# Starting every cross-engine signal semaphore one step up and shifting all signal waits to match

A Trainium2 kernel in raw Bass, reviewed for correctness before it was run.

## The reference

~~~python
import numpy as np
import jax
import jax.numpy as jnp
def _softmax(x, axis=-1):
    return jax.nn.softmax(x, axis=axis)
def _gelu(x):
    return jax.nn.gelu(x, approximate=True)
def _silu(x):
    return jax.nn.silu(x)
def _sigmoid(x):
    return jax.nn.sigmoid(x)
def _layernorm(x, axis=-1, eps=1e-05):
    m = jnp.mean(x, axis=axis, keepdims=True)
    v = jnp.var(x, axis=axis, keepdims=True)
    return (x - m) / jnp.sqrt(v + eps)
def _scatter_add(tgt, idx, src, axis=0):
    return tgt.at[idx].add(src)
def _segment_sum(src, seg, n):
    return jax.ops.segment_sum(src, seg, n)
kernel_name = 'mk_audio_tower_d2_tok_audfeat1024_r4_0070eb'
def setup_inputs(seed: int=0):
    np.random.seed(seed)
    _w = jnp.asarray
    def _rec_inputs():
        import jax
        import jax.numpy as jnp
        _rk = jax.random.key(seed)
        x = -0.000125008 + 0.999885 * jax.random.normal(jax.random.fold_in(_rk, 1), (16, 250, 256), jnp.float32)
        return x
    x = _rec_inputs()
    def _L0_tok_setup():
        import jax, jax.numpy as jnp
        import numpy as np
        H = 32
        DECAY = 0.9
        key = jax.random.key(seed)
        ks = jax.random.split(key, 6)
        B, T, D = (8, 1024, 256)
        x = jax.random.normal(ks[0], (B, T, D), dtype=jnp.float32)
        s = 1.0 / np.sqrt(D)
        Wv = jax.random.normal(ks[1], (D, D), dtype=jnp.float32) * s
        bv = jax.random.normal(ks[2], (D,), dtype=jnp.float32) * s
        Wo = jax.random.normal(ks[3], (D, D), dtype=jnp.float32) * s
        bo = jax.random.normal(ks[4], (D,), dtype=jnp.float32) * s
        w = jnp.asarray(DECAY ** np.arange(H), dtype=jnp.float32)
        decay_w = w / jnp.sum(w)
        return {'x': x, 'Wv': Wv, 'bv': bv, 'Wo': Wo, 'bo': bo, 'decay_w': decay_w}
    _L0_tok_all = _L0_tok_setup()
    _L0_tok_in = {k: v for k, v in _L0_tok_all.items() if k in ('Wv', 'bv', 'Wo', 'bo', 'decay_w')}
    del _L0_tok_all
    def _L0_attn_setup():
        import math
        import jax, jax.numpy as jnp
        import numpy as np
        N_HEAD = 16
        STEP_DIM = 4
        def _make_mask(T):
            m = jnp.tril(jnp.ones((T, T), dtype=jnp.float32))
            cols = jnp.arange(T)
            keep_col = cols % STEP_DIM != STEP_DIM - 1
            return m * keep_col[None, :].astype(jnp.float32)
        key = jax.random.key(seed)
        ks = jax.random.split(key, 9)
        B, T, C = (2, 512, 256)
        s = 1.0 / math.sqrt(C)
        return {'x': jax.random.normal(ks[0], (B, T, C), dtype=jnp.float32), 'Wq': jax.random.normal(ks[1], (C, C), dtype=jnp.float32) * s, 'bq': jnp.zeros((C,), dtype=jnp.float32), 'Wk': jax.random.normal(ks[2], (C, C), dtype=jnp.float32) * s, 'bk': jnp.zeros((C,), dtype=jnp.float32), 'Wv': jax.random.normal(ks[3], (C, C), dtype=jnp.float32) * s, 'bv': jnp.zeros((C,), dtype=jnp.float32), 'Wp': jax.random.normal(ks[4], (C, C), dtype=jnp.float32) * s, 'bp': jnp.zeros((C,), dtype=jnp.float32)}
    _L0_attn_all = _L0_attn_setup()
    _L0_attn_in = {k: v for k, v in _L0_attn_all.items() if k in ('Wq', 'bq', 'Wk', 'bk', 'Wv', 'bv', 'Wp', 'bp')}
    del _L0_attn_all
    def _L0_ffn_setup():
        import jax, jax.numpy as jnp
        import numpy as np
        EXP_W, MAN_W = (4, 3)
        EXP_MAC, MAN_MAC = (5, 10)
        B, S, D = (8, 512, 256)
        H = 4 * D
        def float_quantize(x, exp, man):
            bias = 2 ** (exp - 1) - 1
            min_exp = 1 - bias
            max_val = (2.0 - 2.0 ** (-man)) * 2.0 ** bias
            ax = jnp.abs(x)
            e = jnp.floor(jnp.log2(jnp.where(ax > 0, ax, 1.0)))
            e = jnp.maximum(e, float(min_exp))
            scale = jnp.exp2(e - man)
            q = jnp.round(x / scale) * scale
            q = jnp.where(jnp.abs(q) > max_val, jnp.sign(x) * jnp.inf, q)
            return jnp.where(ax == 0, x, q)
        key = jax.random.key(seed)
        k = jax.random.split(key, 5)
        return {'x': jax.random.normal(k[0], (B, S, D), dtype=jnp.float32), 'w1': jax.random.normal(k[1], (H, D), dtype=jnp.float32) * 0.02, 'b1': jax.random.normal(k[2], (H,), dtype=jnp.float32) * 0.02, 'w2': jax.random.normal(k[3], (D, H), dtype=jnp.float32) * 0.02, 'b2': jax.random.normal(k[4], (D,), dtype=jnp.float32) * 0.02}
    _L0_ffn_all = _L0_ffn_setup()
    _L0_ffn_in = {k: v for k, v in _L0_ffn_all.items() if k in ('w1', 'b1', 'w2', 'b2')}
    del _L0_ffn_all
    def _L1_attn_setup():
        import jax, jax.numpy as jnp
        import numpy as np
        NUM_HEADS = 16
        def _heads(t, B, N, H, hd):
            return t.reshape(B, N, H, hd).transpose(0, 2, 1, 3)
        key = jax.random.key(seed)
        ks = jax.random.split(key, 9)
        B, N, D = (2, 512, 256)
        w = 0.02
        return {'x': jax.random.normal(ks[0], (B, N, D), dtype=jnp.float32), 'wq': jax.random.normal(ks[1], (D, D), dtype=jnp.float32) * w, 'bq': jax.random.normal(ks[2], (D,), dtype=jnp.float32) * w, 'wk': jax.random.normal(ks[3], (D, D), dtype=jnp.float32) * w, 'bk': jax.random.normal(ks[4], (D,), dtype=jnp.float32) * w, 'wv': jax.random.normal(ks[5], (D, D), dtype=jnp.float32) * w, 'bv': jax.random.normal(ks[6], (D,), dtype=jnp.float32) * w, 'wo': jax.random.normal(ks[7], (D, D), dtype=jnp.float32) * w, 'bo': jax.random.normal(ks[8], (D,), dtype=jnp.float32) * w}
    _L1_attn_all = _L1_attn_setup()
    _L1_attn_in = {k: v for k, v in _L1_attn_all.items() if k in ('wq', 'bq', 'wk', 'bk', 'wv', 'bv', 'wo', 'bo')}
    del _L1_attn_all
    def _L1_ffn_setup():
        import jax, jax.numpy as jnp
        import numpy as np
        EXPERT_NUM = 8
        CAPACITY = 100
        key = jax.random.key(seed)
        k1, k2, k3 = jax.random.split(key, 3)
        B, S, H, E = (8, 512, 256, EXPERT_NUM)
        x = jax.random.normal(k1, (B, S, H), dtype=jnp.float32)
        w_gate = jax.random.normal(k2, (H, E), dtype=jnp.float32) * 0.02
        w_expert = jax.random.normal(k3, (H, H), dtype=jnp.float32) * 0.02
        b_expert = jnp.zeros((H,), dtype=jnp.float32)
        return {'x': x, 'w_gate': w_gate, 'w_expert': w_expert, 'b_expert': b_expert}
    _L1_ffn_all = _L1_ffn_setup()
    _L1_ffn_in = {k: v for k, v in _L1_ffn_all.items() if k in ('w_gate', 'w_expert', 'b_expert')}
    del _L1_ffn_all
    return {'x': x, 'L0_tok_Wv': _L0_tok_in['Wv'], 'L0_tok_bv': _L0_tok_in['bv'], 'L0_tok_Wo': _L0_tok_in['Wo'], 'L0_tok_bo': _L0_tok_in['bo'], 'L0_tok_decay_w': _L0_tok_in['decay_w'], 'L0_attn_Wq': _L0_attn_in['Wq'], 'L0_attn_bq': _L0_attn_in['bq'], 'L0_attn_Wk': _L0_attn_in['Wk'], 'L0_attn_bk': _L0_attn_in['bk'], 'L0_attn_Wv': _L0_attn_in['Wv'], 'L0_attn_bv': _L0_attn_in['bv'], 'L0_attn_Wp': _L0_attn_in['Wp'], 'L0_attn_bp': _L0_attn_in['bp'], 'L0_ffn_w1': _L0_ffn_in['w1'], 'L0_ffn_b1': _L0_ffn_in['b1'], 'L0_ffn_w2': _L0_ffn_in['w2'], 'L0_ffn_b2': _L0_ffn_in['b2'], 'L1_attn_wq': _L1_attn_in['wq'], 'L1_attn_bq': _L1_attn_in['bq'], 'L1_attn_wk': _L1_attn_in['wk'], 'L1_attn_bk': _L1_attn_in['bk'], 'L1_attn_wv': _L1_attn_in['wv'], 'L1_attn_bv': _L1_attn_in['bv'], 'L1_attn_wo': _L1_attn_in['wo'], 'L1_attn_bo': _L1_attn_in['bo'], 'L1_ffn_w_gate': _L1_ffn_in['w_gate'], 'L1_ffn_w_expert': _L1_ffn_in['w_expert'], 'L1_ffn_b_expert': _L1_ffn_in['b_expert']}
def reference(x, L0_tok_Wv, L0_tok_bv, L0_tok_Wo, L0_tok_bo, L0_tok_decay_w, L0_attn_Wq, L0_attn_bq, L0_attn_Wk, L0_attn_bk, L0_attn_Wv, L0_attn_bv, L0_attn_Wp, L0_attn_bp, L0_ffn_w1, L0_ffn_b1, L0_ffn_w2, L0_ffn_b2, L1_attn_wq, L1_attn_bq, L1_attn_wk, L1_attn_bk, L1_attn_wv, L1_attn_bv, L1_attn_wo, L1_attn_bo, L1_ffn_w_gate, L1_ffn_w_expert, L1_ffn_b_expert):
    import jax
    import jax.numpy as jnp
    def _L0_tok_ref(x, Wv, bv, Wo, bo, decay_w):
        import jax, jax.numpy as jnp
        import numpy as np
        H = 32
        DECAY = 0.9
        B, T, D = x.shape
        Hlen = decay_w.shape[0]
        x_pad = jnp.pad(x, ((0, 0), (Hlen, 0), (0, 0)))
        kernel = jnp.broadcast_to(decay_w[:, None, None], (Hlen, 1, D))
        s = jax.lax.conv_general_dilated(x_pad, kernel, window_strides=(1,), padding='VALID', dimension_numbers=('NWC', 'WIO', 'NWC'), feature_group_count=D)
        attended = s @ Wv.T + bv * jnp.sum(decay_w)
        return attended @ Wo.T + bo
    def _L0_attn_ref(x, Wq, bq, Wk, bk, Wv, bv, Wp, bp):
        import math
        import jax, jax.numpy as jnp
        import numpy as np
        N_HEAD = 16
        STEP_DIM = 4
        def _make_mask(T):
            m = jnp.tril(jnp.ones((T, T), dtype=jnp.float32))
            cols = jnp.arange(T)
            keep_col = cols % STEP_DIM != STEP_DIM - 1
            return m * keep_col[None, :].astype(jnp.float32)
        B, T, C = x.shape
        H = N_HEAD
        D = C // H
        def heads(y):
            return y.reshape(B, T, H, D).transpose(0, 2, 1, 3)
        q = heads(x @ Wq + bq)
        k = heads(x @ Wk + bk)
        v = heads(x @ Wv + bv)
        att = jnp.einsum('bhtd,bhsd->bhts', q, k) * (1.0 / math.sqrt(D))
        mask = _make_mask(T)
        att = jnp.where(mask[None, None, :, :] == 0, -jnp.inf, att)
        att = jax.nn.softmax(att, axis=-1)
        y = jnp.einsum('bhts,bhsd->bhtd', att, v)
        y = y.transpose(0, 2, 1, 3).reshape(B, T, C)
        return y @ Wp + bp
    def _L0_ffn_ref(x, w1, b1, w2, b2):
        import jax, jax.numpy as jnp
        import numpy as np
        EXP_W, MAN_W = (4, 3)
        EXP_MAC, MAN_MAC = (5, 10)
        B, S, D = (8, 512, 256)
        H = 4 * D
        def float_quantize(x, exp, man):
            bias = 2 ** (exp - 1) - 1
            min_exp = 1 - bias
            max_val = (2.0 - 2.0 ** (-man)) * 2.0 ** bias
            ax = jnp.abs(x)
            e = jnp.floor(jnp.log2(jnp.where(ax > 0, ax, 1.0)))
            e = jnp.maximum(e, float(min_exp))
            scale = jnp.exp2(e - man)
            q = jnp.round(x / scale) * scale
            q = jnp.where(jnp.abs(q) > max_val, jnp.sign(x) * jnp.inf, q)
            return jnp.where(ax == 0, x, q)
        h = jax.nn.relu(jnp.einsum('bsd,hd->bsh', x, w1) + b1)
        hq = float_quantize(h, EXP_W, MAN_W)
        wq = float_quantize(w2, EXP_W, MAN_W)
        bq = float_quantize(b2, EXP_MAC, MAN_MAC)
        out = jnp.einsum('bsh,dh->bsd', hq, wq) + bq
        out = float_quantize(out, EXP_MAC, MAN_MAC)
        return out
    def _L1_attn_ref(x, wq, bq, wk, bk, wv, bv, wo, bo):
        import jax, jax.numpy as jnp
        import numpy as np
        NUM_HEADS = 16
        def _heads(t, B, N, H, hd):
            return t.reshape(B, N, H, hd).transpose(0, 2, 1, 3)
        B, N, D = x.shape
        H = NUM_HEADS
        hd = D // H
        q = _heads(x @ wq.T + bq, B, N, H, hd)
        k = _heads(x @ wk.T + bk, B, N, H, hd)
        v = _heads(x @ wv.T + bv, B, N, H, hd)
        q2 = jnp.sum(q * q, axis=-1)
        k2 = jnp.sum(k * k, axis=-1)
        qk = jnp.einsum('bhid,bhjd->bhij', q, k)
        d2 = jnp.maximum(q2[..., :, None] + k2[..., None, :] - 2.0 * qk, 1e-12)
        attn = jax.nn.softmax(-jnp.sqrt(d2), axis=-1)
        out = jnp.einsum('bhij,bhjd->bhid', attn, v)
        out = out.transpose(0, 2, 1, 3).reshape(B, N, D)
        return out @ wo.T + bo
    def _L1_ffn_ref(x, w_gate, w_expert, b_expert):
        import jax, jax.numpy as jnp
        import numpy as np
        EXPERT_NUM = 8
        CAPACITY = 100
        B, S, H = x.shape
        E, C = (EXPERT_NUM, CAPACITY)
        hs = x.reshape(-1, H)
        logits = hs @ w_gate
        probs = jax.nn.softmax(logits, axis=1)
        best = jnp.argmax(probs, axis=1)
        mask = jax.nn.one_hot(best, E, dtype=jnp.int32)
        gate = jnp.sum(probs * mask.astype(probs.dtype), axis=1)
        locations = jnp.cumsum(mask, axis=0) - 1
        mask = mask * (locations < C).astype(jnp.int32)
        loc_sum = jnp.sum(locations * mask, axis=1)
        new_gates = gate[:, None] * mask.astype(probs.dtype)
        loc_oh = jax.nn.one_hot(loc_sum, C, dtype=probs.dtype)
        combine = new_gates[:, :, None] * loc_oh[:, None, :]
        dispatch = (combine != 0).astype(hs.dtype)
        dispatched = jnp.einsum('tec,th->ech', dispatch, hs).reshape(E * C, H)
        expert_out = dispatched @ w_expert + b_expert
        combined = combine.reshape(-1, E * C) @ expert_out
        return combined.reshape(B, S, H)
    h = _L0_tok_ref(x, L0_tok_Wv, L0_tok_bv, L0_tok_Wo, L0_tok_bo, L0_tok_decay_w)
    h = h + _L0_attn_ref(_layernorm(h, axis=-1), L0_attn_Wq, L0_attn_bq, L0_attn_Wk, L0_attn_bk, L0_attn_Wv, L0_attn_bv, L0_attn_Wp, L0_attn_bp)
    h = h + _L0_ffn_ref(_layernorm(h, axis=-1), L0_ffn_w1, L0_ffn_b1, L0_ffn_w2, L0_ffn_b2)
    h = h + _L1_attn_ref(_layernorm(h, axis=-1), L1_attn_wq, L1_attn_bq, L1_attn_wk, L1_attn_bk, L1_attn_wv, L1_attn_bv, L1_attn_wo, L1_attn_bo)
    h = h + _L1_ffn_ref(_layernorm(h, axis=-1), L1_ffn_w_gate, L1_ffn_w_expert, L1_ffn_b_expert)
    return h
_drawn_inputs = setup_inputs
def setup_inputs(seed=0):
    import zlib
    import numpy as np
    out = dict(_drawn_inputs(seed))
    spreads = {'L0_attn_bq': (0.0, 0.268),
     'L0_attn_bk': (0.0, 2.0),
     'L0_attn_bv': (0.0, 0.1),
     'L0_attn_bp': (0.0, 0.1),
     'L1_ffn_b_expert': (0.0, 0.8)}
    factors = {'L0_ffn_b1': 5.109,
     'L1_attn_wq': 8.0,
     'L1_attn_bq': 178.345,
     'L1_attn_wk': 8.0,
     'L1_attn_bk': 200.0,
     'L1_attn_bv': 7.491,
     'L1_attn_bo': 2.67,
     'L1_ffn_w_gate': 3.22}
    for name, (base, spread) in spreads.items():
        noise = np.random.default_rng([zlib.crc32(name.encode()), seed]).standard_normal(out[name].shape)
        drawn = base * np.exp(spread * noise) if base else spread * noise
        out[name] = jnp.asarray(drawn.astype(out[name].dtype))
    for name, factor in factors.items():
        out[name] = (out[name] * factor).astype(out[name].dtype)
    return out
~~~

## The kernel before

This version passed the check below.

Parts that the change does not touch are left out, as marked.

~~~python
from contextlib import ExitStack
import concourse.bass as bass
from concourse import mybir
ALU = mybir.AluOpType
ACT = mybir.ActivationFunctionType
AX = mybir.AxisListType
F32 = mybir.dt.float32
F16 = mybir.dt.float16
BF16 = mybir.dt.bfloat16
F8 = mybir.dt.float8e4
P = 128
B = 16
TIN = 250
T = TIN + 1
TP = 256
T1 = T - P
D = 256
NH = 16
HD = D // NH
HPH = P // HD
HID = 4 * D
NE = 8
TAPS = 32
CAP = 100.0
EPS = 1e-5
GUARD = 1e-12
ROWM = 3 * HD
MSCALE = 256.0
NSCALE = 16.0
BIG = 60000.0
NEG = -1e30
FIRST = ["tok_s", "tok_h", "f_t", "f_qkv", "f_a0", "f_a1", "f_a2", "f_a3", "f_m",
         "f_b0", "f_b1", "f_b2", "f_b3", "f_b4", "f_n", "f_o", "f_t2", "ff_a0", "ff_a1", "ff_a2",
         "ff_a3", "ff_b"]
SECOND = ["g_t", "g_qkv", "g_sq", "g_a0", "g_a1", "g_a2", "g_a3", "g_m", "g_b0", "g_b1", "g_b2",
          "g_b3", "g_b4", "g_b5", "g_b6", "g_b7", "g_b8", "g_b9", "g_n", "g_o", "g_t2", "moe", "route"]
BOTH = ["g_t", "tok_s", "g_qkv", "tok_h", "g_sq", "f_t", "f_qkv", "g_a0", "f_a0", "g_a1", "f_a1",
        "g_a2", "f_a2", "g_a3", "f_a3", "g_m", "f_m", "g_b0", "f_b0", "g_b1", "f_b1", "g_b2",
        "f_b2", "g_b3", "f_b3", "g_b4", "f_b4", "g_b5", "f_n", "g_b6", "f_o", "g_b7", "f_t2",
        "g_b8", "ff_a0", "g_b9", "ff_a1", "g_n", "ff_a2", "g_o", "ff_a3", "g_t2", "moe",
        "ff_b", "route"]
assert sorted(BOTH) == sorted(FIRST + SECOND)
GENERAL = {"tok_s": 1, "tok_h": 1, "f_t": 1, "f_qkv": 3, "f_m": 1, "f_n": 3, "f_o": 1, "f_t2": 1,
           "ff_a0": 1, "ff_a1": 1, "ff_a2": 1, "ff_a3": 1, "ff_b": 1,
           "g_t": 1, "g_qkv": 3, "g_sq": 1, "g_m": 1, "g_n": 3, "g_o": 1, "g_t2": 1, "moe": 2,
           "route": 1}
SCORES = {**{f"f_a{g}": 3 for g in range(4)}, **{f"f_b{g}": 4 for g in range(4)},
          **{f"g_a{g}": 4 for g in range(4)}, **{f"g_b{g}": 2 for g in range(8)}}
VALUES = {**{f"f_b{g}": 1 for g in range(1, 5)}, **{f"g_b{g}": 1 for g in (3, 5, 7, 9)}}
class Count:
    def __init__(self, const, per=0, turn=None):
        self.const, self.per, self.turn = const, per, turn
    def plus(self, n):
        return Count(self.const + n, self.per, self.turn)
    def wait(self, eng, sem):
        if self.per == 0:
            if self.const > 0:
                eng.wait_ge(sem, self.const)
        else:
            eng.wait_ge(sem, self.turn * self.per + self.const)
class Signal:
    def __init__(self, sem, per, by=1):
        self.sem, self.per, self.by = sem, per, by
    def inc(self, ins):
        return ins.then_inc(self.sem, self.by)
    def wait(self, eng, b, n=None):
        n = self.per if n is None else n
        Count(b.const * self.per * self.by + n * self.by, b.per * self.per * self.by, b.turn).wait(eng, self.sem)
    def wait_before(self, eng, b):
        self.wait(eng, b, 0)
class Banks:
    def __init__(self, tiles, full, uses):
        self.tiles, self.full, self.readers = tiles, full, {}
        self.place, self.users = {}, {}
        for seg, order in (("first", FIRST), ("loop", BOTH), ("last", SECOND)):
            users = self.users[seg] = [[] for _ in tiles]
            turns = [(stage, k) for stage in order for k in range(uses.get(stage, 0))]
            for at, turn in enumerate(turns):
                self.place[seg, turn] = (at % len(tiles), len(users[at % len(tiles)]))
                users[at % len(tiles)].append(turn)
    def take(self, pe, seg, stage, k, it):
        i, n = self.place[seg, (stage, k)]
        if n > 0:
            before = self.users[seg][i][n - 1]
            signal, count = self.readers[before]
            signal.wait(pe, sequence(seg, before[0], it), count)
        elif seg != "first":
            before = self.users["loop"][i][-1]
            signal, _ = self.readers[before]
            last = sequence("loop", before[0], it).plus(-1)
            signal.wait(pe, last if seg == "loop" else Count(last.const + B - 1))
            if seg == "loop":
                self.readers[self.users["first"][i][-1]][0].wait(pe, Count(0, 1, it))
        return self.tiles[i], self.full[i]
    def read(self, eng, seg, stage, k, it):
        i, n = self.place[seg, (stage, k)]
        first, loop = len(self.users["first"][i]), len(self.users["loop"][i])
        turns = {"first": Count(n + 1), "loop": Count(first + n + 1, loop, it),
                 "last": Count(first + (B - 1) * loop + n + 1)}[seg]
        turns.wait(eng, self.full[i])
        return self.tiles[i]
def sequence(seg, stage, it):
    if seg == "first":
        return Count(0)
    if seg == "last":
        return Count(B - 1)
    return Count(0, 1, it) if stage in SECOND else Count(1, 1, it)
def build(nc, x, conv, wts, out):
    with ExitStack() as ctx:
        def sb(name, shape, dt=F32):
            return ctx.enter_context(nc.sbuf_tensor(name, shape, dt))
        def sem(name):
            return ctx.enter_context(nc.semaphore(name))
        def signal(name, per, by=1):
            return Signal(sem(name), per, by)
        banks = [ctx.enter_context(nc.psum_tensor(f"bank{i}", [P, 512], F32)) for i in range(8)]
        gen = Banks(banks[0:3], [sem(f"general_full{i}") for i in range(3)], GENERAL)
        sco = Banks(banks[3:7], [sem(f"scores_full{i}") for i in range(4)], SCORES)
        val = Banks(banks[7:8], [sem("values_full")], VALUES)
        wc = sb("wc", [P, 2, D])
        toep = sb("toep", [P, 2, TP])
        wf = {n: sb(f"wf_{n}", [P, 2, D]) for n in "qkvo"}
        wg = {n: sb(f"wg_{n}", [P, 2, D]) for n in "qkvo"}
        w1 = sb("w1", [P, 2, HID])
        w2 = sb("w2", [P, HID // P, D], F8)
        weg = sb("weg", [P, 2, D + NE])
        row = {n: sb(f"row_{n}", [P, D]) for n in ("bo", "fv", "fo", "b2", "gv", "go", "be")}
        hbias, b2q = sb("hbias", [P, D]), sb("b2q", [P, D], F16)
        col = sb("col", [P, 10])
        colk = sb("colk", [P, 4])
        col1 = sb("col1", [P, HID // P])
        bvb = sb("bvb", [P, 2, P])
        dw, dws = sb("dw", [P, TAPS]), sb("dws", [P, 1])
        zeros = sb("zeros", [P, P])
        ident, identb = sb("ident", [P, P]), sb("identb", [P, P], BF16)
        mask_q, mask_k = sb("mask_q", [P, P], BF16), sb("mask_k", [P, P], BF16)
        tri, ones = sb("tri", [P, P], BF16), sb("ones", [P, P], BF16)
        heads_of = sb("heads_of", [P, 2, NH])
        iota_e, rank_e = sb("iota_e", [P, 2, NE], mybir.dt.int32), sb("rank_e", [P, 2, NE])
        lead = sb("lead", [1, 5, TP], F16)
        epsc = sb("epsc", [P, 1])
        class Half:
            def __init__(self, h):
                self.h = sb(h + "_h", [P, 2, D])
                self.hb = sb(h + "_hb", [P, 2, D])
                self.y = sb(h + "_y", [P, 2, D])
                self.yt = sb(h + "_yt", [P, 2, TP])
                self.y2 = sb(h + "_y2", [P, 2, D])
                self.yt2 = sb(h + "_yt2", [P, 2, TP])
                self.parts = {n: sb(f"{h}_{n}", [P, 2, TP], F16) for n in ("qh", "ql", "kh", "kl")}
                self.Q = sb(h + "_Q", [P, NH, TP], F16)
                self.K = sb(h + "_K", [P, NH, TP], F16)
                self.V = sb(h + "_V", [P, 2, NH, 32])
                self.ext = sb(h + "_ext", [P, 2, NH])
                self.pv = sb(h + "_pv", [P, 4, TP])
                self.o = sb(h + "_o", [P, 2, D])
                self.ot = sb(h + "_ot", [P, 2, TP])
                self.rs = sb(h + "_rs", [P, 2, NH])
                self.st = sb(h + "_st", [P, 2, 6])
                self.mv = sb(h + "_mv", [P, 2, 2])
                self.ln = sb(h + "_ln", [P, 3, 2])
        f, g = Half("f"), Half("g")
        NPR = 8
        fpr = sb("fpr", [P, NPR, 384])
        gpr = sb("gpr", [P, NPR, 512])
        xs = sb("xs", [P, 2, D])
        st_ = sb("st_", [P, 2, TP])
        nm = sb("nm", [NH, TP], F16)
        h8 = sb("h8", [P, HID // P, TP], F8)
        ffo = sb("ffo", [P, 2, D], F16)
        hg = g.h
        sq = sb("sq", [P, 2, 2, TP])
        wvt, wot = sq[:, 0], sq[:, 1]
        w2raw = gpr[:, :, 0:D]
        nh_, nl_ = sb("nh_", [NH, 2, TP], F16), sb("nl_", [NH, 2, TP], F16)
        near = sb("near", [P, 2, NH])
        near16 = sb("near16", [NH, TP], F16)
        nearb = sb("nearb", [P, NH, TP], F16)
        z = sb("z", [P, 2, D])
        lg = sb("lg", [P, 2, NE])
        r = {n: sb("r_" + n, [P, 2, NE]) for n in ("dif", "ex", "eq", "code", "loc", "kept")}
        oh = sb("oh", [P, 2, NE], BF16)
        r1 = {n: sb("s_" + n, [P, 2]) for n in ("mx", "sum", "gate", "cmx", "kept", "g")}
        carry = sb("carry", [P, NE])
        res = sb("res", [P, 2, D])
        near_d = nc.dram_tensor("near_scratch", (NH, TP), F16, kind="Internal").ap()
        loaded = sem("loaded")
        made = sem("made")
        pre_pe, pre_dve, pre_act = sem("pre_pe"), sem("pre_dve"), sem("pre_act")
        rows_set = sem("rows_set")
        x_in = signal("x_in", 2, 16)
        s_sT = signal("sT_ready", 1)
        out_done = signal("out_done", 2, 16)
        class Sig:
            def __init__(self, h, ln):
                self.h = signal(h + "_h_ready", 1)
                self.ln = signal(h + "_ln", 7)
                self.lna = signal(h + "_ln_act", 2)
                self.yt = signal(h + "_yt_ready", 1)
                self.high = signal(h + "_high", 4)
                self.rest = signal(h + "_rest", 4)
                self.v = signal(h + "_v_ready", 1)
                self.hb = signal(h + "_hb_ready", 1)
                self.pv = signal(h + "_pv_ready", 4)
                self.rs = signal(h + "_rs_ready", 2)
                self.o = signal(h + "_o_ready", 2)
                self.ot = signal(h + "_ot_ready", 1)
                self.h2 = signal(h + "_h2_ready", 1)
                self.ln2 = signal(h + "_ln2", 7)
                self.lna2 = signal(h + "_ln2_act", 2)
                self.yt2 = signal(h + "_yt2_ready", 1)
                self.pr = signal(h + "_probs", NH if h == "f" else NH // 2)
        sf, sg = Sig("f", 0), Sig("g", 0)
        f_stack = signal("f_stack", 13, 16)
        f_ext = signal("f_ext", 12)
        f_nm = signal("f_negmax", 1)
        f_row = signal("f_max_row", 1, 16)
        f_hid = signal("f_hidden", 8)
        f_h2b = signal("f_out16", 1)
        g_stack = signal("g_stack", 16, 16)
        g_sq = signal("g_squares", 2)
        g_nh, g_nl = signal("g_norm_high", 1), signal("g_norm_rest", 1)
        g_ext = signal("g_ext", NH)
        g_guard = signal("g_guarded", 1)
        g_ln = signal("g_near", 2)
        g_n16 = signal("g_near16", 1)
        g_nd = signal("g_near_out", 1, 16)
        g_nb = signal("g_near_in", 1, 16)
        g_cl = signal("g_clamped", NH)
        g_log = signal("g_log", NH // 2)
        g_dist = signal("g_dist", NH // 2)
        g_shift = signal("g_shifted", NH)
        m_z = signal("z_ready", 4)
        m_ex = signal("m_exp", 1)
        m_r = signal("routing", 13)
        m_out = signal("result", 2)
        gen.readers = {
            ("tok_s", 0): (s_sT, 1), ("tok_h", 0): (sf.h, 1), ("f_t", 0): (sf.yt, 1), ("g_t", 0): (sg.yt, 1),
            ("f_m", 0): (f_nm, 1), ("g_m", 0): (g_n16, 1), ("f_o", 0): (sf.h2, 1), ("g_o", 0): (sg.h2, 1),
            ("f_t2", 0): (sf.yt2, 1), ("g_t2", 0): (sg.yt2, 1), ("ff_b", 0): (f_h2b, 1), ("g_sq", 0): (g_nl, 1),
            ("moe", 0): (m_z, 2), ("moe", 1): (m_z, 4), ("route", 0): (m_r, 10),
            **{(f"ff_a{k}", 0): (f_hid, 2 * k + 2) for k in range(4)},
            **{(h + "_qkv", k): (s.rest, 2 * k + 2) for h, s in (("f", sf), ("g", sg)) for k in range(2)},
            ("f_qkv", 2): (sf.v, 1), ("g_qkv", 2): (sg.v, 1),
            **{(h + "_n", k): (s.o, k + 1) for h, s in (("f", sf), ("g", sg)) for k in range(2)},
            ("f_n", 2): (sf.ot, 1), ("g_n", 2): (sg.ot, 1)}
        sco.readers = {
            **{(f"f_a{n}", k): (f_ext, 3 * n + k + 1) for n in range(4) for k in range(3)},
            **{(f"f_b{n}", k): (sf.pr, 4 * n + k + 1) for n in range(4) for k in range(4)},
            **{(f"g_a{n}", k): (g_ext, 4 * n + k + 1) for n in range(4) for k in range(4)},
            **{(f"g_b{n}", k): (g_cl, 2 * n + k + 1) for n in range(8) for k in range(2)}}
        val.readers = {**{(f"f_b{n}", 0): (sf.pv, n) for n in range(1, 5)},
                       **{(f"g_b{n}", 0): (sg.pv, (n - 1) // 2) for n in (3, 5, 7, 9)}}
        MADE = 25
        settles = sem("settles")
        def settled(eng):
            eng.sem_inc(settles, 1)
        NLOAD = 2 + 8 + 2 + 2 + 2 + 7 + 5 + 2
        block = ctx.enter_context(nc.Block())
        def segments(eng):
            for stage in FIRST:
                yield "first", stage, sequence("first", stage, None), None
            with eng.Fori(0, B - 1) as it:
                for stage in BOTH:
                    yield "loop", stage, sequence("loop", stage, it), it
            for stage in SECOND:
                yield "last", stage, sequence("last", stage, None), None
        def index(b):
            return b.const if b.per == 0 else b.turn + b.const
        @block.sync
        def _(sp):
            def halves(w):
                return w.rearrange("(k p) n -> p k n", p=P)
            def load(dst, src):
                sp.dma_start(dst, src).then_inc(loaded, 16)
            load(wvt, halves(wts["tok_Wv"]))
            load(wot, halves(wts["tok_WoT"]))
            for n in "qkvo":
                load(wf[n][:], halves(wts["f_" + n]))
                load(wg[n][:], halves(wts["g_" + n]))
            load(toep[:, 0, :], conv[0:P, :])
            load(toep[0:TIN - P, 1, :], conv[P:TIN, :])
            load(w1[:], halves(wts["w1T"]))
            load(w2raw, wts["w2T"].rearrange("(k p) n -> p k n", p=P))
            load(weg[:, :, 0:D], halves(wts["we"]))
            load(weg[:, :, D:], halves(wts["wgate"]))
            for n in row:
                load(row[n][:], bass.AP(wts["b_" + n].tensor, 0, [[0, P], [1, D]]))
            for i, n in enumerate(("cf_q", "cf_k", "cg_q", "cg_k", "c_tok")):
                load(col[:, 2 * i:2 * i + 2], wts[n])
            load(col1[:], wts["c_b1"])
            load(dw[:], bass.AP(wts["decay"].tensor, 0, [[0, P], [1, TAPS]]))
            sp.wait_ge(made, MADE)
            def lead_row(n):
                return bass.AP(lead[:].tensor, n * TP, [[5 * TP, 1], [0, NH], [1, TP]])
            for dst, at, src in ((f.Q, ROWM, 3), (f.K, ROWM, 1), (f.K, ROWM + 1, 0), (g.Q, ROWM + 2, 2),
                                 (g.Q, ROWM + 3, 2), (g.K, ROWM, 2), (g.K, ROWM + 1, 2)):
                sp.dma_start(dst[at:at + 1, :, :], lead_row(src))\
                  .then_inc(rows_set, 16)
            def stack(half, sig, b, count):
                for n in range(2):
                    hs = slice(n * HPH, (n + 1) * HPH)
                    sig.high.wait(sp, b, 1 + n)
                    settled(sp)
                    for at in (0, HD):
                        count.inc(sp.dma_start(half.Q[at:at + HD, hs, :], half.parts["qh"][:, n, :]))
                    sig.high.wait(sp, b, 3 + n)
                    settled(sp)
                    for at in (0, 2 * HD):
                        count.inc(sp.dma_start(half.K[at:at + HD, hs, :], half.parts["kh"][:, n, :]))
                for n in range(2):
                    hs = slice(n * HPH, (n + 1) * HPH)
                    sig.rest.wait(sp, b, 1 + n)
                    settled(sp)
                    count.inc(sp.dma_start(half.Q[2 * HD:3 * HD, hs, :], half.parts["ql"][:, n, :]))
                    sig.rest.wait(sp, b, 3 + n)
                    settled(sp)
                    count.inc(sp.dma_start(half.K[HD:2 * HD, hs, :], half.parts["kl"][:, n, :]))
            for seg, stage, b, it in segments(sp):
                i = index(b)
                if stage == "tok_s":
                    if seg == "loop":
                        sf.h.wait(sp, b, 0)
                        settled(sp)
                    x_in.inc(sp.dma_start(xs[:, 0, :], x[bass.ds(i, 1), 0:P, :].rearrange("o p d -> (o p) d")))
                    x_in.inc(sp.dma_start(xs[0:TIN - P, 1, :], x[bass.ds(i, 1), P:TIN, :].rearrange("o p d -> (o p) d")))
                if stage == "f_qkv":
                    sf.pv.wait(sp, b, 0)
                    settled(sp)
                    stack(f, sf, b, f_stack)
                    f_stack.inc(sp.dma_start(f.Q[ROWM + 1:ROWM + 2, :, :], lead_row(4)))
                if stage == "f_m":
                    f_nm.wait(sp, b)
                    settled(sp)
                    f_ext.wait(sp, b)
                    settled(sp)
                    f_row.inc(sp.dma_start(f.Q[ROWM + 1:ROWM + 2, :, :], nm[:, :]))
                if stage == "g_qkv":
                    sg.pv.wait(sp, b, 0)
                    settled(sp)
                    stack(g, sg, b, g_stack)
                if stage == "g_sq":
                    g_nh.wait(sp, b)
                    settled(sp)
                    g_nl.wait(sp, b)
                    settled(sp)
                    for n, part in enumerate((nh_, nl_)):
                        g_stack.inc(sp.dma_start(g.Q[ROWM + n:ROWM + n + 1, :, :], part[:, 0, :]))
                        g_stack.inc(sp.dma_start(g.K[ROWM + 2 + n:ROWM + 3 + n, :, :], part[:, 1, :]))
                if stage == "g_m":
                    g_n16.wait(sp, b)
                    settled(sp)
                    g_nb.wait(sp, b, 0)
                    settled(sp)
                    g_nd.inc(sp.dma_start(near_d, near16[:, :]))
                    g_nd.wait(sp, b)
                    settled(sp)
                    g_shift.wait(sp, b, 0)
                    settled(sp)
                    g_nb.inc(sp.dma_start(nearb[:], bass.AP(near_d.tensor, 0, [[0, P], [TP, NH], [1, TP]])))
                if stage == "route":
                    m_out.wait(sp, b, 1)
                    settled(sp)
                    out_done.inc(sp.dma_start(out[bass.ds(i, 1), 0:P, :].rearrange("o p d -> (o p) d"), res[:, 0, :]))
                    m_out.wait(sp, b, 2)
                    settled(sp)
                    out_done.inc(sp.dma_start(out[bass.ds(i, 1), P:T, :].rearrange("o p d -> (o p) d"), res[0:T1, 1, :]))
            out_done.wait(sp, Count(B - 1))
        @block.gpsimd
        def _(po):
            n = 0
            def step(ins):
                nonlocal n
                n += 1
                ins.then_inc(made, 1)
            def settle():
                po.wait_ge(made, n)
            for t in (f.Q, f.K, g.Q, g.K, zeros, ident, identb, mask_q, mask_k, heads_of, lead, epsc):
                step(po.memset(t[:], EPS if t is epsc else 0.0))
            step(po.memset(tri[:], 1.0))
            step(po.memset(ones[:], 1.0))
            settle()
            for t in (ident, identb):
                step(po.affine_select(out=t[:], in_=t[:], compare_op=ALU.not_equal, fill=1.0, base=0,
                                      pattern=[[-1, P]], channel_multiplier=1))
            step(po.affine_select(out=mask_q[:], in_=mask_q[:], compare_op=ALU.is_ge, fill=NEG, base=0,
                                  pattern=[[-1, P]], channel_multiplier=1))
            step(po.affine_select(out=mask_k[:], in_=mask_k[:], compare_op=ALU.is_ge, fill=NEG, base=0,
                                  pattern=[[1, P]], channel_multiplier=-1))
            step(po.affine_select(out=tri[:], in_=tri[:], compare_op=ALU.is_ge, fill=0.0, base=0,
                                  pattern=[[1, P]], channel_multiplier=-1))
            step(po.iota(iota_e[:], pattern=[[0, 2], [-1, NE]], base=NE, channel_multiplier=0))
            step(po.memset(lead[0:1, 0, :], MSCALE))
            step(po.memset(lead[0:1, 2, :], NSCALE))
            step(po.memset(lead[0:1, 3, :], BIG))
            step(po.memset(lead[0:1, 1, :].rearrange("o (s c) -> o s c", c=4)[:, :, 3], -BIG))
            settle()
            step(po.tensor_copy(rank_e[:], iota_e[:]))
            assert n == MADE, n
            po.wait_ge(pre_dve, 1)
            for seg, stage, b, it in segments(po):
                if stage == "f_qkv":
                    sf.h.wait(po, b)
                    sg.h.wait(po, b, 0)
                    sf.hb.inc(po.tensor_tensor(f.hb[:], f.h[:], row["fo"][:, None, :].to_broadcast([P, 2, D]), ALU.add))
                if stage == "g_qkv":
                    sg.h.wait(po, b)
                    m_out.wait(po, b, 0)
                    sg.hb.inc(po.tensor_tensor(g.hb[:], g.h[:], row["go"][:, None, :].to_broadcast([P, 2, D]), ALU.add))
                if stage.startswith("g_b") and 1 <= int(stage[3:]) <= 8:
                    n2 = int(stage[3:]) - 1
                    if n2 == 0:
                        g_nb.wait(po, b)
                    g_dist.wait(po, b, n2 + 1)
                    for h in (2 * n2, 2 * n2 + 1):
                        t = gpr[:, h % NPR, :]
                        g_shift.inc(po.tensor_tensor(
                            t.rearrange("p (k i) -> p k i", k=2), t.rearrange("p (k i) -> p k i", k=2),
                            nearb[:, h:h + 1, :].to_broadcast([P, 2, TP]), ALU.subtract))
        @block.scalar
        def _(ac):
            nc.scalar.preload_act_table_set("natural_log_exp_and_others")
            def norm_scale(half, ln, lna, at, b):
                ln.wait(ac, b, 2)
                lna.inc(ac.activation(half.ln[:, 0, :], half.mv[:, :, 1], ACT.Ln, bias=epsc[:, 0:1]))
                lna.wait(ac, b, 1)
                lna.inc(ac.activation(half.ln[:, 1, :], half.ln[:, 0, :], ACT.Exp, scale=-0.5))
            def high_parts(seg, stage, b, it, half, sig, cq, ck, kscale):
                for k, (name, c) in enumerate((("qh", cq), ("kh", ck))):
                    bank = gen.read(ac, seg, stage, k, it)
                    for n in range(2):
                        sig.high.inc(ac.activation(half.parts[name][:, n, :], bank[:, n * TP:(n + 1) * TP],
                                                   ACT.Identity, bias=c[:, n:n + 1]))
            def evict(seg, stage, k, it, dst, sig):
                bank = gen.read(ac, seg, stage, k, it)
                ins = ac.activation(dst, bank[:, 0:512], ACT.Copy)
                sig.inc(ins)
            for seg, stage, b, it in segments(ac):
                if stage == "tok_s":
                    bank = gen.read(ac, seg, stage, 0, it)
                    s_sT.inc(ac.activation(st_[:].rearrange("p k t -> p (k t)"), bank[:, :], ACT.Copy))
                if stage in ("tok_h", "g_t"):
                    half, sig = (f, sf) if stage == "tok_h" else (g, sg)
                    norm_scale(half, sig.ln, sig.lna, 0, b)
                if stage in ("f_t", "g_t"):
                    half, sig = (f, sf) if stage == "f_t" else (g, sg)
                    bank = gen.read(ac, seg, stage, 0, it)
                    sig.yt.inc(ac.activation(half.yt[:].rearrange("p k t -> p (k t)"), bank[:, :], ACT.Copy))
                if stage == "f_qkv":
                    f_stack.wait(ac, b, 0)
                    high_parts(seg, stage, b, it, f, sf, col[:, 0:2], col[:, 2:4], 1.0)
                if stage == "g_qkv":
                    g_stack.wait(ac, b, 0)
                    high_parts(seg, stage, b, it, g, sg, col[:, 4:6], colk[:, 0:2], 1.0)
                    sg.rest.wait(ac, b, 0)
                if stage == "g_qkv":
                    for k, (c, s) in enumerate(((col[:, 4:6], 1.0), (colk[:, 2:4], 0.5))):
                        bank = gen.read(ac, seg, stage, k, it)
                        for n in range(2):
                            ins = ac.activation(sq[:, k, n, :], bank[:, n * TP:(n + 1) * TP], ACT.Square,
                                                bias=c[:, n:n + 1], scale=s)
                        g_sq.inc(ins)
                if stage == "g_sq":
                    bank = gen.read(ac, seg, stage, 0, it)
                    g_nh.inc(ac.activation(nh_[:].rearrange("p k t -> p (k t)"), bank[0:NH, :], ACT.Copy, scale=1 / NSCALE))
                if stage == "f_m":
                    bank = gen.read(ac, seg, stage, 0, it)
                    f_nm.inc(ac.activation(nm[:, :], bank[0:NH, 0:TP], ACT.Copy, scale=-1 / MSCALE))
                if stage == "g_m":
                    g_guard.wait(ac, b)
                    g_ln.inc(ac.activation(near[:], g.ext[:], ACT.Ln))
                    g_ln.wait(ac, b, 1)
                    g_ln.inc(ac.activation(near[:], near[:], ACT.Exp, scale=0.5))
                    bank = gen.read(ac, seg, stage, 0, it)
                    g_n16.inc(ac.activation(near16[:, :], bank[0:NH, 0:TP], ACT.Copy))
                if stage.startswith("f_b"):
# ... lines 477 to 488 left out
                if stage.startswith("g_b"):
                    n2 = int(stage[3:])
                    def pair(n):
                        return gpr[:, 2 * n % NPR:2 * n % NPR + 2, :].rearrange("p h t -> p (h t)")
                    if n2 < 8:
                        g_cl.wait(ac, b, 2 * n2 + 2)
# ... lines 495 to 527 left out
        def _(pe):
            pe.wait_ge(loaded, 16 * NLOAD)
            pe.wait_ge(made, MADE)
            pe.wait_ge(pre_dve, 1)
            pe.wait_ge(rows_set, 16 * 7)
# ... lines 533 to 732 left out
        def _(ve):
            ve.wait_ge(loaded, 16 * NLOAD)
            ve.wait_ge(made, MADE)
            own = sem("pre_steps")
            n_own = 0
            def step(ins):
# ... lines 739 to 743 left out
            def pair(t):
                return t[:].rearrange("p a b -> p (a b)")
            step(ve.tensor_copy(w2[:], w2raw, saturate=False))
            step(ve.tensor_copy(b2q[:], row["b2"][:]))
# ... lines 748 to 767 left out
            def wide(t):
                return t[:, None, :].to_broadcast([P, 2, D])
            def two(bank):
                return bank[:, 0:512].rearrange("p (k d) -> p k d", k=2)
            def norm(half, src, dst, ln, lna, b):
                for k in range(2):
# ... lines 774 to 794 left out
            for seg, stage, b, it in segments(ve):
# ... lines 796 to 885 left out
                if stage == "route":
                    def wide2(t):
                        return t[:, :, None].to_broadcast([P, 2, NE])
                    k = 0
                    def link(ins):
# ... lines 891 to 915 left out
def _rows(a, n):
    return a.reshape(1, n)
def kernel(**inputs):
    import numpy as np
# ... lines 920 to 923 left out
    def cols(v):
        return np.ascontiguousarray(v.reshape(-1, P).T)
    w = {
        "tok_Wv": a["L0_tok_Wv"], "tok_WoT": a["L0_tok_Wo"].T,
# ... lines 928 to 945 left out
    for name, v in [("x", a["x"]), ("conv", conv)] + list(w.items()):
        v = np.ascontiguousarray(v)
        arrays["in_" + name] = v
        args[name] = nc.dram_tensor("in_" + name, v.shape, mybir.dt.from_np(v.dtype), kind="ExternalInput").ap()
    out = nc.dram_tensor("out_0", (B, T, D), F32, kind="ExternalOutput").ap()
    build(nc, args["x"], args["conv"], {n: args[n] for n in w}, out)
    r = run(nc, [arrays], core_ids=[0])
    return r.results[0]["out_0"]
~~~

## The change

Each `Signal` now begins one step above zero: the sync engine adds `by` to every registered signal before it issues the first load. Every wait through `Signal.wait` asks for one step more, so the number of producer steps it stands for is unchanged. Inside the loop, a wait for "nothing made yet" on the first trip then has a positive target that the start step meets. The `signals` list collects the signals as they are created so that none is left out.

~~~diff
--- before.py
+++ after.py
@@ -60,13 +60,17 @@
             eng.wait_ge(sem, self.turn * self.per + self.const)
 class Signal:
     def __init__(self, sem, per, by=1):
         self.sem, self.per, self.by = sem, per, by
+    def start(self, eng):
+        eng.sem_inc(self.sem, self.by)
     def inc(self, ins):
         return ins.then_inc(self.sem, self.by)
     def wait(self, eng, b, n=None):
         n = self.per if n is None else n
-        Count(b.const * self.per * self.by + n * self.by, b.per * self.per * self.by, b.turn).wait(eng, self.sem)
+        made = b.const * self.per + n
+        if b.per or made > 0:
+            Count((made + 1) * self.by, b.per * self.per * self.by, b.turn).wait(eng, self.sem)
     def wait_before(self, eng, b):
         self.wait(eng, b, 0)
 class Banks:
     def __init__(self, tiles, full, uses):
@@ -110,10 +114,12 @@
         def sb(name, shape, dt=F32):
             return ctx.enter_context(nc.sbuf_tensor(name, shape, dt))
         def sem(name):
             return ctx.enter_context(nc.semaphore(name))
+        signals = []
         def signal(name, per, by=1):
-            return Signal(sem(name), per, by)
+            signals.append(Signal(sem(name), per, by))
+            return signals[-1]
         banks = [ctx.enter_context(nc.psum_tensor(f"bank{i}", [P, 512], F32)) for i in range(8)]
         gen = Banks(banks[0:3], [sem(f"general_full{i}") for i in range(3)], GENERAL)
         sco = Banks(banks[3:7], [sem(f"scores_full{i}") for i in range(4)], SCORES)
         val = Banks(banks[7:8], [sem("values_full")], VALUES)
@@ -272,8 +278,10 @@
             def halves(w):
                 return w.rearrange("(k p) n -> p k n", p=P)
             def load(dst, src):
                 sp.dma_start(dst, src).then_inc(loaded, 16)
+            for s in signals:
+                s.start(sp)
             load(wvt, halves(wts["tok_Wv"]))
             load(wot, halves(wts["tok_WoT"]))
             for n in "qkvo":
                 load(wf[n][:], halves(wts["f_" + n]))
~~~

## The check

The check is the build for the chip, then a run in the instruction-level simulator with its race detector on. The run must end, and the outputs must be finite and agree with the reference within bounds. The ways it can end:

A. it passes
B. a data race: two accesses to the same memory (SBUF, PSUM or DRAM) that nothing orders, a PSUM bank conflict among them
C. a semaphore race: a wait that different increments can meet, or an increment or clear that is not ordered with a wait and can change what the wait sees
D. deadlock or hang: instructions wait on each other for ever, whether the build finds the cycle, the simulator stops, or the run times out
E. NaN or inf turns up in an output or on the way
F. wrong values: finite, but they differ from the reference by more than the check allows
G. a read of memory that was never written or still holds another tile's data, or an access out of bounds
H. the build refuses the kernel: no space, an operand or instruction that the hardware rules do not allow, or a check of the builder such as low-precision accumulation
I. the chip stops the program with an error

## The review, before the run

**Arithmetic of the shift.** The old target was `(b.const*per + n)*by` plus `turn*b.per*per*by`. The new one is `(made + 1)*by` with the same turn term, so every target rises by exactly `by`, which is what `start` adds.
- With `b.per == 0`, the old code skipped the wait when the target was not positive. The guard `if b.per or made > 0` skips exactly the same cases. In the first segment `f_stack.wait(ac, b, 0)` is still absent.
- The last wait, `out_done.wait(sp, Count(B - 1))`, has made = 15·2 + 2 = 32 and target 33·16 = 528. The supply is 16 + 32·16 = 528.
- `g_stack` ends at 16 + 16·16·16 = 4112, against 4096 before. That is no new order of size.

**First-trip targets.** `Banks.take` uses `.plus(-1)`.
- For the bank last read by `route`, `m_r` with n = 10 and per = 13 gave −3 at turn 0 and now gives −2. It is still non-positive, as it was in the passing version.
- For `g_cl` the values −3..0 become −2..1. The 1 is met by the start step alone.
- `g_shift.wait(sp, b, 0)` and `m_out.wait(po, b, 0)` also become 1 on trip 0, and no producer step is needed.

**Deadlock.** The starts are SP's first instructions and wait on nothing. All visible signals are created before `nc.Block()`, so the list is full when the sync body runs. `Signal` is built only in `signal()`. Raw semaphores (`loaded`, `made`, `pre_*`, `rows_set`, `settles`, the bank `full` ones) do not use the new formula and are not started.

**Two incrementers on one semaphore.** This is the main risk. If a start could land after a producer's steps, made + 1 producer steps could meet a wait meant for the start plus made.
- SP runs `s.start(sp)` before any `load`. PE and DVE wait `loaded` at `16 * NLOAD`, so their work follows every start.
- ACT's first signal step (`s_sT`) follows `gen.read`, whose bank is filled by PE after its `loaded` wait.
- GpSimd waits `pre_dve`, which DVE raises after its own `loaded` wait, before its first `sf.hb.inc`.
- SP's DMA signals are issued after the starts in SP's own program order.

Every start is therefore ordered before every other step on the same semaphore, and before every wait on it.

**DMA signals.** `x_in`, `out_done`, `f_stack`, `f_row`, `g_stack`, `g_nd` and `g_nb` now get a plain `sem_inc` of 16 before any DMA uses them. The Trainium skill's "DMA: Bandwidth & Descriptors" asks for a dedicated semaphore that is zero at first DMA use, with waits at multiples of 16. The multiples hold: 16 + 16·n against `(made + 1)*16`. The zero-at-start advice does not hold. A wait still needs all the DMAs it needed before, because the 16 is already present. Only a builder or simulator check of that rule could object.

**Memory, banks, numerics.** No tile, address, instruction operand or engine order changes. A wait stands for the same producer step as before, so reuse of SBUF and PSUM is ordered as in the passing version.

**Hidden lines.** A direct `wait_ge` on a signal's semaphore in the omitted parts would now pass one step early. All visible code goes through `Signal.wait`, including the `readers` tables.

**Least trust:** the sync engine's `sem_inc` on semaphores that other engines and DMAs also raise, above all the DMA ones.

A 0.70, B 0.03, C 0.13, D 0.04, E 0.01, F 0.01, G 0.01, H 0.06, I 0.01

Forecast: A

## The result

The version passed the check.

## Which parts matter

Each of these was run through the same check:

- the change without its part at lines 68 to 68 (from `Count(b.const * self.per * self.by + n * self.by, b.per * self.per * s`) of the kernel before: read memory that it had not written, or went out of bounds ("RuntimeError: Attempt to read data for sbuf tensor f_qh (id: 52) accessed memory that's uninitialized")

## Why

The change has two halves that must agree. `start` adds `by` to every signal, and `Signal.wait` asks for `(made + 1) * self.by` where it used to ask for made times `by`. Each wait therefore stands for the same producer step as in the version that passed.

**The two halves together.** One part was left out and run. With the old line 68 kept and the starts still in place, the simulator stopped on `Attempt to read data for sbuf tensor f_qh (id: 52) accessed memory that's uninitialized`.

The printed code explains that stop. In the first segment `sequence` gives `Count(0)`, so `sig.high.wait(sp, b, 1 + n)` with n = 0 asks for 1 on `f_high`. The start has already made it 1. ACT, which writes `half.parts[name]` in `high_parts`, has not run yet.

SP gets there early. Before that wait it waits only for `made`, and in the first segment `sf.pv.wait(sp, b, 0)` emits no wait. It then issues the DMA out of `half.parts["qh"]`, which is the tensor `f_qh`. With the new formula the target is 2, so one ACT step is needed.

**Starts against the other increments.** A start that landed late would let producer steps stand in for it. SP issues all starts before its first `load`. PE and DVE open with `wait_ge(loaded, 16 * NLOAD)`. NLOAD is 30, and the loads printed in the sync body count 2 + 8 + 2 + 2 + 2 + 7 + 5 + 2 = 30, so that wait needs every load. Each load is issued after the starts, so the wait cannot pass before them.

ACT raises its first signal, `s_sT`, after `gen.read`, which waits for a bank filled by PE. GpSimd raises `sf.hb` after `po.wait_ge(pre_dve, 1)` and `sf.h.wait(po, b)`. DMA signals are issued by SP itself, after its own starts.

**Waits for nothing made.** The guard `if b.per or made > 0` emits a wait exactly where the old code did in the first and last segments. In the loop at turn 0, a wait with made = 0 now asks for `by`, which the start supplies.

For banks reused from the loop, `take` drops the reader's count (`signal, _ = self.readers[before]`), so `n` is `per` and `.plus(-1)` gives these turn-0 targets:
- `m_r`, per 13: 0 became 1.
- `m_z`, per 4: 0 became 1.
- `g_cl`, per 16, and `g_pv_ready`, per 4: 0 became 1.
- `f_h2b`: `ff_b` counts one trip ahead, so 1 became 2, that is the start plus the step made in the first segment.

**The end.** `out_done.wait(sp, Count(B - 1))` asks for (15·2 + 2 + 1)·16 = 528. The supply is 16 + 32·16 = 528.

**Small slips that would break it (not run).** A signal built outside `signal()` would get no start, and its waits would each ask for one producer step more than they stand for. A raw `wait_ge` on a signal's semaphore would pass one step early.

**Not settled.** The line that raises `pre_dve` and most of the PE and DVE bodies are left out, so their signal use rests on the pass. The version before passed without the raised start, so this check did not need it.

## On a chip

The pass leaves open whether a chip accepts DMA completion semaphores such as `x_in` and `g_stack` that already hold 16 from `sem_inc` when their first DMA is issued. The Trainium skill's "DMA: Bandwidth & Descriptors" asks for a semaphore that is zero at first DMA use; the code keeps multiples of 16 but not the zero, and nothing shown tests this on hardware.

## The review in hindsight

The review forecast A and was right. The deciding step was to compare supply with target, "every target rises by exactly `by`, which is what `start` adds", and then to order the starts: "SP runs `s.start(sp)` before any `load`." The run with line 68 put back confirms the first step from the other side, because with the starts alone a wait passes one step early.

The 0.13 for C was a fair place for doubt. The review closed it through `loaded`, and that needs no count of the loads: every printed increment of `loaded` follows the starts in SP's order. The review's turn-0 targets for `m_r` and `g_cl` are wrong, because `take` drops the reader's count: both went from 0 to 1, and the start alone meets the 1, so the forecast does not suffer. Its GpSimd link relies on DVE raising `pre_dve`, and that line is left out. The doubt over DMA semaphores that do not start at zero did not show in this check, and it stays open for a chip.

## What to carry to other kernels

When a semaphore's starting value moves, check that every wait target moves by the same amount; here the start without the shifted wait let a DMA read a tile that had not been written. Work out the targets on the first trip and after the last, including waits that are skipped and targets that are zero. Then find the chain that puts the initial increment before any producer's increment on the same semaphore.
